# Two-layer crystal-graph convolution: gated edge messages, mean aggregation, batch norm, residuals

A Trainium2 kernel in raw Bass, and a series of changes to it. Each change is traced through the code, then its result is given.

The tensor engine builds per-node source and target tables through `make`, five 128-row blocks per unit, and the scalar and vector engines copy them out of `ps` so that the sync engine can store them to DRAM. For destination-sorted edges each layer runs over groups of 1024 edges in `run_groups`: source rows are gathered, gates and softplus are formed on the scalar and vector engines, and one-hot matmuls total the messages over 64-node windows, which the vector engine adds to `sums`. In layer 0 the neighbour counts are inverted, `spread_inverse` spreads them over the partitions into `ps` banks in 512-column chunks, and `take_inverse` copies each chunk to `inverse`. `update_nodes` then combines `sums`, `inverse` and the batch-norm terms into `hT`, one 640-column unit at a time. All order between engines comes from semaphores, chiefly `inverse_made`, `inverse_taken`, `nodes_updated`, `unit_made` and the per-slot `rows_landed`.

## The inputs

The reference program's inputs, by name, type and shape:

~~~text
x: float32 [3125, 128]
src: int32 [103125]
dst: int32 [103125]
edge_attr_64: float32 [103125, 64]
L0_gnn_Wf1: float32 [320, 128]
L0_gnn_bf1: float32 [128]
L0_gnn_Ws1: float32 [320, 128]
L0_gnn_bs1: float32 [128]
L0_gnn_gamma1: float32 [128]
L0_gnn_beta1: float32 [128]
L0_gnn_rmean1: float32 [128]
L0_gnn_rvar1: float32 [128]
L0_gnn_Wf2: float32 [320, 128]
L0_gnn_bf2: float32 [128]
L0_gnn_Ws2: float32 [320, 128]
L0_gnn_bs2: float32 [128]
L0_gnn_gamma2: float32 [128]
L0_gnn_beta2: float32 [128]
L0_gnn_rmean2: float32 [128]
L0_gnn_rvar2: float32 [128]
~~~

## The kernel

This version passes the check below. Parts that the changes do not touch are left out, as marked.

~~~python
from contextlib import ExitStack
import concourse.bass as bass
from concourse import mybir
F32 = mybir.dt.float32
I32 = mybir.dt.int32
ALU = mybir.AluOpType
ACT = mybir.ActivationFunctionType
AX_X = mybir.AxisListType.X
P = 128
WINDOW = 64
GROUP = 8
QUAD = 4
QUADS = GROUP // QUAD
UNIT = 5
BANK = 512
EPS = 1e-5
LAYERS = 2
def edge_groups(edges):
    return -(-edges // (P * GROUP))
def padded_nodes(nodes):
    return -(-(nodes + WINDOW + 1) // (P * UNIT)) * P * UNIT
def cgconv_kernel(nc, nodes, edges, x_rows, x_cols, src_cols, dst_cols, dst_row, edge_feats, w_src, w_dst,
                  w_edge, bias, params, out):
    F = x_rows.shape[1]
    FE = edge_feats.shape[0]
    C = 2 * F
    NODES = x_rows.shape[0]
    BLOCKS = NODES // P
    UNITS = BLOCKS // UNIT
    UCOLS = UNIT * P
    GROUPS = dst_cols.shape[1] // GROUP
    TILES = GROUPS * GROUP
    QN = GROUPS * QUADS
    GE = GROUP * P
    QC = QUAD * C
    CHUNKS = [(c, min(BANK, NODES - c)) for c in range(0, NODES, BANK)]
    NCH = len(CHUNKS)
    assert F == P and FE + WINDOW == P and GROUPS > 3
    source_table = [nc.dram_tensor(f"source_table{l}", (NODES, C), F32).ap() for l in range(LAYERS)]
    target_table = [nc.dram_tensor(f"target_table{l}", (NODES, C), F32).ap() for l in range(LAYERS)]
    with ExitStack() as ctx:
        def sb(name, shape, dt=F32):
            return ctx.enter_context(nc.sbuf_tensor(name, shape, dt))
        def sem(name):
            return ctx.enter_context(nc.semaphore(name))
# ... lines 46 to 56 left out
        rstd = sb("rstd", [P, BLOCKS])
        wsrc = sb("wsrc", [P, LAYERS, C])
        wdst = sb("wdst", [P, LAYERS, C])
        biasb = sb("biasb", [P, LAYERS, C])
        par = sb("par", [P, LAYERS, 4])
        spread = sb("spread", [P, LAYERS])
        scale = sb("scale", [P, LAYERS])
        shift = sb("shift", [P, LAYERS])
        meanscale = sb("meanscale", [P, LAYERS])
        right = sb("right", [P, LAYERS, 2, C])
        ident = sb("ident", [P, P])
        ones = sb("ones", [P, P])
# ... lines 69 to 80 left out
        left = sb("left", [P, 2, GE])
        dst_b = sb("dst_b", [WINDOW, 2, GE], I32)
        src_i = sb("src_i", [P, 2, GROUP], I32)
        gathered = sb("gathered", [P, 4, QC])
        z = sb("z", [P, 4, QC])
        soft = sb("soft", [P, 4, QC])
        message = sb("message", [P, 4, QUAD * F])
        onehot = sb("onehot", [P, 2, GROUP * WINDOW])
        slot_i = sb("slot_i", [P, 2], I32)
        all_onehot = rows[:, :, :].rearrange("p b f -> p (b f)")
        ps = ctx.enter_context(nc.psum_tensor("ps", [P, 8 * BANK], F32))
        Z_AT = [0, QC]
        SUM_AT = [4 * BANK, 5 * BANK]
        CNT_AT = [6 * BANK, 7 * BANK]
        UNIT_AT = [0, 3 * BANK]
        INVERSE_SLOTS = 4
        x_landed = [sem(f"x_landed{u}") for u in range(UNITS)]
        xT_landed = sem("xT_landed")
        targets_landed = sem("targets_landed")
        source_weights_landed = sem("source_weights_landed")
        weights_landed = sem("weights_landed")
        params_landed = sem("params_landed")
        filled = sem("filled")
        constants_ready = sem("constants_ready")
        stats_ready = sem("stats_ready")
        moments_ready = sem("moments_ready")
        deviation_ready = sem("deviation_ready")
        rstd_ready = sem("rstd_ready")
        normed = sem("normed")
        weights_ready = sem("weights_ready")
        spread_done = sem("spread_done")
# ... lines 112 to 159 left out
        PLAN = [("t", 0, 0)]
# ... lines 161 to 165 left out
        def takes(eng_kind, item):
            return sum((k == "d") == (eng_kind == "dve") for k, *_ in PLAN[:PLAN.index(item) + 1])
        USES = [-(-GROUPS // 2), GROUPS // 2]
        def landings(layer, q, i):
            return i + (layer * USES[q] + 1)
        LAST_GROUP = GROUPS - 1
        SPARE = TILES - -(-edges // P)
        LAST_SLOT = 2 * (LAST_GROUP % 2) + 1
        assert SPARE < QUAD
        def rows_value(layer, q, h, i):
            value = landings(layer, q, i) * 16 * QUAD
            if 2 * q + h == LAST_SLOT:
                last = isinstance(i, int) and 2 * i + q == LAST_GROUP
                value = value - 16 * SPARE * (layer + last)
            return value
        def table_unit(table, u):
            return table[u * UCOLS:(u + 1) * UCOLS, :].rearrange("(k p) c -> p k c", p=P)
        def wait_taken(eng, item):
            kind = "dve" if item[0] == "d" else "act"
            eng.wait_ge(dve_took if kind == "dve" else act_took, takes(kind, item))
        def stage_total(layer, s):
            return 16 * (layer + 1) * len(range(s, UNITS, 2))
        def stage(table, u):
            ring = gathered if table == 0 else z
            flat = ring[:, :, :].rearrange("p s c -> p (s c)")
            at = (u % 2) * UNIT * C
            return flat[:, at:at + UNIT * C].rearrange("p (k c) -> p k c", c=C)
        def stage_wait(eng, layer, table, u):
            before = layer * len(range(u % 2, UNITS, 2)) + u // 2
            if before:
                eng.wait_ge(stage_stored[table][u % 2], 16 * before)
        def run_groups(eng, step, ahead):
            peel = 2 + ahead // 2 * 2
            last = peel + (GROUPS - 1 - peel) // 2 * 2
            for g in range(peel):
                step(g, g % 2, g // 2)
            with eng.Fori(peel // 2, last // 2) as i:
                step(2 * i, 0, i)
                step(2 * i + 1, 1, i)
            for g in range(last, GROUPS + ahead):
                step(g, g % 2, g // 2)
        def is_sorted(eng):
            eng.wait_ge(flag_ready, 1)
            return eng.value_load(sorted_flag[0:1, 0:1], min_val=0, max_val=1)
        @block.sync
        def _(sp):
# ... lines 212 to 220 left out
            sp.dma_start(biasb[:, :, :], bias.rearrange("l c -> (l c)").rearrange("(a l c) -> a l c", a=1, l=LAYERS)
                         .broadcast_to([P, LAYERS, C])).then_inc(weights_landed, 16)
            def store_table(layer, table, dram):
                for u in range(UNITS):
                    wait_taken(sp, ("sd"[table], layer, u))
                    sp.dma_start(table_unit(dram, u), stage(table, u)).then_inc(stage_stored[table][u % 2], 16)
            def load_edges(layer, g, q, i):
# ... lines 228 to 240 left out
                sp.dma_start(dst_b[:, q, :],
                             dst_row[bass.ds(g * GE, GE)].rearrange("(a e) -> a e", a=1)
                             .broadcast_to([WINDOW, GE])).then_inc(dst_landed[q], 16)
                sp.dma_start(left[WINDOW:P, q, :], edge_feats[:, bass.ds(g * GE, GE)])\
                    .then_inc(feats_landed[q], 16)
            def load_window(layer, g, q):
                first = sp.value_load(dst_i[0:1, bass.ds(g * GROUP, 1)], min_val=0, max_val=nodes - 1)
                sp.dma_start(right[0:WINDOW, layer, q, :], target_table[layer][bass.ds(first, WINDOW), :])\
                    .then_inc(window_landed[q], 16)
            def group_loads(layer):
                def step(g, q, i):
                    if not (isinstance(g, int) and g < 2):
                        load_edges(layer, g, q, i)
                    load_window(layer, g, q)
                return step
            def target_stored(layer):
                store_table(layer, 1, target_table[layer])
                for s in range(2):
                    sp.wait_ge(stage_stored[1][s], stage_total(layer, s))
            def general_loads(layer):
                with sp.Fori(0, TILES) as t:
                    T = t + layer * TILES
                    sp.wait_ge(g_added, T * NCH + 1)
                    sp.sem_inc(loads_open, 1)
                    sp.dma_start(slot_i[:, 0:1], src_cols[:, bass.ds(t, 1)],
                                 allow_slow_non_contiguous=True).then_inc(g_loaded, 16)
                    sp.dma_start(slot_i[:, 1:2], dst_cols[:, bass.ds(t, 1)],
                                 allow_slow_non_contiguous=True).then_inc(g_loaded, 16)
                    sp.dma_start(left[WINDOW:P, 0, 0:P], edge_feats[:, bass.ds(t * P, P)])\
                        .then_inc(g_loaded, 16)
            sp.wait_ge(targets_landed, 16)
            flag = None
            for layer in range(LAYERS):
                store_table(layer, 0, source_table[layer])
                if flag is None:
                    flag = is_sorted(sp)
                with sp.If(flag == 1):
                    if layer == 0:
                        load_edges(layer, 0, 0, 0)
                        load_edges(layer, 1, 1, 0)
                    target_stored(layer)
                    run_groups(sp, group_loads(layer), 0)
                    if layer + 1 < LAYERS:
                        load_edges(layer + 1, 0, 0, 0)
                        load_edges(layer + 1, 1, 1, 0)
                    else:
                        sp.sem_inc(loads_open, 1)
                with sp.Else():
                    target_stored(layer)
                    general_loads(layer)
                if layer == 0:
                    sp.dma_start(xT[:, :], x_cols).then_inc(xT_landed, 16)
            for u in range(UNITS):
                sp.wait_ge(nodes_updated, UNITS * LAYERS + u + 1)
                sp.dma_start(out[:, u * UCOLS:(u + 1) * UCOLS], hT[:, u * UCOLS:(u + 1) * UCOLS])\
                    .then_inc(out_stored, 16)
            sp.wait_ge(out_stored, 16 * UNITS)
        @block.gpsimd
        def _(pool):
            nc.gpsimd.memset(eps[:, :], EPS).then_inc(constants_ready, 1)
            nc.gpsimd.memset(ones[:, :], 1.0).then_inc(constants_ready, 1)
            nc.gpsimd.memset(ident[:, :], 0.0).then_inc(filled, 1)
            pool.wait_ge(filled, 1)
            nc.gpsimd.affine_select(out=ident[:, :], in_=ident[:, :], compare_op=ALU.not_equal, fill=1.0,
                                    base=0, pattern=[[-1, P]], channel_multiplier=1)\
                .then_inc(constants_ready, 1)
            nc.gpsimd.iota(part_id[:, :], [[0, 1]], base=0, channel_multiplier=1,
                           allow_small_or_imprecise_dtypes=True).then_inc(constants_ready, 1)
            nc.gpsimd.iota(node_ids[:, :], [[1, NODES]], base=0, channel_multiplier=0,
                           allow_small_or_imprecise_dtypes=True).then_inc(constants_ready, 1)
            nc.gpsimd.memset(counts[:, :], 0.0).then_inc(constants_ready, 1)
            nc.gpsimd.memset(sums[:, :], 0.0).then_inc(g_added, 1)
            def gathers(layer):
                def step(g, q, i):
                    pool.wait_ge(src_landed[q], 16 * landings(layer, q, i))
                    for h in range(QUADS):
                        n = g * QUADS + h + layer * QN
                        slot = 2 * q + h
                        if not (isinstance(n, int) and n < 4):
                            pool.wait_ge(z_added, n - 3)
                        pool.sem_inc(gather_open, 1)
                        last = isinstance(g, int) and g == LAST_GROUP and h == QUADS - 1
                        for k in range(QUAD - SPARE * last):
                            t = h * QUAD + k
                            pool.indirect_dma_start(
                                out=gathered[:, slot, k * C:(k + 1) * C], out_offset=None,
                                in_=source_table[layer],
                                in_offset=bass.IndirectOffsetOnAxis(ap=src_i[:, q, t:t + 1], axis=0))\
                                .then_inc(rows_landed[slot], 16)
                return step
            def general_gathers(layer):
                with pool.Fori(0, TILES) as t:
                    T = t + layer * TILES
                    pool.wait_ge(g_loaded, (T + 1) * 48)
                    pool.sem_inc(g_open, 1)
                    for k, table in enumerate((source_table, target_table)):
                        pool.indirect_dma_start(
                            out=gathered[:, 0, k * C:(k + 1) * C], out_offset=None, in_=table[layer],
                            in_offset=bass.IndirectOffsetOnAxis(ap=slot_i[:, k:k + 1], axis=0))\
                            .then_inc(g_rows, 16)
            flag = None
            for layer in range(LAYERS):
                if layer:
                    pool.wait_ge(update_half, layer * UNITS)
                    nc.gpsimd.memset(sums[:, :], 0.0).then_inc(cleared, 1)
                for s in range(2):
                    pool.wait_ge(stage_stored[0][s], stage_total(layer, s))
                if flag is None:
                    flag = is_sorted(pool)
                with pool.If(flag == 1):
                    run_groups(pool, gathers(layer), 0)
                with pool.Else():
                    general_gathers(layer)
        @block.scalar
        def _(act):
            act.dma_start(par[:, :, :], params).then_inc(params_landed, 16)
            act.dma_start(wsrc[:, :, :], w_src.rearrange("l p c -> p l c")).then_inc(source_weights_landed, 16)
            act.wait_ge(params_landed, 16)
            act.wait_ge(constants_ready, 1)
            nc.scalar.activation(spread[:, :], par[:, :, 3], ACT.Sqrt, bias=eps[:, 0:1]).then_inc(spread_done, 1)
            def take_rows(u):
                act.wait_ge(unit_made, PLAN.index(("t", 0, u)) + 1)
                at = UNIT_AT[PLAN.index(("t", 0, u)) % 2]
                nc.scalar.activation(hT[:, u * UCOLS:(u + 1) * UCOLS], ps[:, at:at + UCOLS], ACT.Relu)\
                    .then_inc(act_took, 1)
            for u in range(UNITS):
                act.wait_ge(moments_ready, (u + 1) * UNIT)
                blocks = slice(u * UNIT, (u + 1) * UNIT)
                nc.scalar.activation(deviation[:, blocks], moments[:, blocks, 1], ACT.Sqrt, bias=eps[:, 0:1])\
                    .then_inc(deviation_ready, 1)
            nc.scalar.preload_act_table_set("natural_log_exp_and_others")
            def take_source(layer, u):
                i = PLAN.index(("s", layer, u))
                act.wait_ge(unit_made, i + 1)
                stage_wait(act, layer, 0, u)
                at = UNIT_AT[i % 2]
                nc.scalar.activation(stage(0, u), ps[:, at:at + UNIT * C].rearrange("p (k c) -> p k c", c=C),
                                     ACT.Copy).then_inc(act_took, 1)
            def softplus_gates(layer):
                def gate(n, s):
                    act.wait_ge(soft_ready, n + 1)
                    half = soft[:, s, :].rearrange("p (t c) -> p t c", c=C)[:, :, 0:F]
                    nc.scalar.activation(half, half, ACT.Exp, scale=-1.0).then_inc(gates_ready, 1)
                def step(g, q, i):
                    for h in range(QUADS):
                        n = g * QUADS + h + layer * QN
                        s = 2 * q + h
                        if not (isinstance(g, int) and g >= GROUPS):
                            act.wait_ge(z_added, n + 1)
                            if not (isinstance(n, int) and n < 4):
                                act.wait_ge(messages_ready, n - 3)
                            nc.scalar.activation(soft[:, s, :], z[:, s, :], ACT.Abs).then_inc(act_step, 1)
                            act.wait_ge(act_step, 2 * n + 1)
                            nc.scalar.activation(soft[:, s, :], soft[:, s, :], ACT.Exp, scale=-1.0)\
                                .then_inc(act_step, 1)
                            act.wait_ge(act_step, 2 * n + 2)
                            nc.scalar.activation(soft[:, s, :], soft[:, s, :], ACT.Ln, bias=1.0)\
                                .then_inc(logs_ready, 1)
                            if not (isinstance(g, int) and g == 0 and h == 0):
                                gate(n - 1, (s - 1) % 4)
                        elif g == GROUPS and h == 0:
                            gate(n - 1, (s - 1) % 4)
                return step
            def general_softplus(layer):
                with act.Fori(0, TILES) as t:
                    T = t + layer * TILES
                    act.wait_ge(g_dve, T * 5 + 2)
                    nc.scalar.activation(soft[:, 0, 0:C], z[:, 1, 0:C], ACT.Abs).then_inc(g_act, 1)
                    act.wait_ge(g_act, T * 4 + 1)
                    nc.scalar.activation(soft[:, 0, 0:C], soft[:, 0, 0:C], ACT.Exp, scale=-1.0).then_inc(g_act, 1)
                    act.wait_ge(g_act, T * 4 + 2)
                    nc.scalar.activation(soft[:, 0, 0:C], soft[:, 0, 0:C], ACT.Ln, bias=1.0).then_inc(g_act, 1)
                    act.wait_ge(g_dve, T * 5 + 4)
                    nc.scalar.activation(soft[:, 0, 0:F], soft[:, 0, 0:F], ACT.Exp, scale=-1.0).then_inc(g_act, 1)
            def take_inverse():
                for c, (at, width) in enumerate(CHUNKS):
                    act.wait_ge(inverse_made, c + 1)
                    bank = c % INVERSE_SLOTS * BANK
                    nc.scalar.activation(inverse[:, at:at + width], ps[:, bank:bank + width], ACT.Copy)\
                        .then_inc(inverse_taken, 1)
            flag = None
            for layer in range(LAYERS):
                for kind, l, u in PLAN:
                    if l == layer and kind == "t":
                        take_rows(u)
                    elif l == layer and kind == "s":
                        take_source(layer, u)
                if flag is None:
                    flag = is_sorted(act)
                with act.If(flag == 1):
                    run_groups(act, softplus_gates(layer), 1)
                with act.Else():
                    general_softplus(layer)
                if layer == 0:
                    take_inverse()
        @block.vector
        def _(dve):
            def row_moments(u):
                dve.wait_ge(x_landed[u], 16)
                for b in range(u * UNIT, (u + 1) * UNIT):
                    nc.vector.bn_stats(stats[:, b, :], rows[:, b, :]).then_inc(stats_ready, 1)
                for b in range(u * UNIT, (u + 1) * UNIT):
                    dve.wait_ge(stats_ready, b + 1)
                    nc.vector.bn_aggr(moments[:, b, :], stats[:, b, :]).then_inc(moments_ready, 1)
            def norm_rows(u):
                dve.wait_ge(deviation_ready, u + 1)
                blocks = slice(u * UNIT, (u + 1) * UNIT)
                nc.vector.reciprocal(rstd[:, blocks], deviation[:, blocks]).then_inc(rstd_ready, 1)
                dve.wait_ge(rstd_ready, u + 1)
                for b in range(u * UNIT, (u + 1) * UNIT):
                    nc.vector.tensor_scalar(rows[:, b, :], rows[:, b, :], moments[:, b, 0:1], rstd[:, b:b + 1],
                                            ALU.subtract, ALU.mult).then_inc(normed, 1)
            row_moments(0)
            for u in range(1, UNITS):
                row_moments(u)
                norm_rows(u - 1)
                if u == 1:
                    dve.wait_ge(source_weights_landed, 16)
                    nc.vector.tensor_scalar(wsrc[:, :, 0:F], wsrc[:, :, 0:F], -1.0, None, ALU.mult)\
                        .then_inc(weights_ready, 1)
            norm_rows(UNITS - 1)
            dve.wait_ge(targets_landed, 16)
            nc.vector.tensor_copy(dst_f[:, :], dst_i[:, :]).then_inc(base_step, 1)
            nc.vector.tensor_copy(base_row[0:1, :], dst_i[0:1, 0:TILES:GROUP]).then_inc(base_row_ready, 1)
            dve.wait_ge(base_spread, 1)
            nc.vector.tensor_copy(base[:, :], ps[:, CNT_AT[1]:CNT_AT[1] + GROUPS]).then_inc(base_step, 1)
            dve.wait_ge(base_step, 2)
            dve.wait_ge(constants_ready, 6)
# ... lines 469 to 501 left out
            def take_target(layer):
                for u in range(UNITS):
                    i = PLAN.index(("d", layer, u))
                    dve.wait_ge(unit_made, i + 1)
                    stage_wait(dve, layer, 1, u)
                    at = UNIT_AT[i % 2]
                    nc.vector.tensor_tensor(stage(1, u),
                                            ps[:, at:at + UNIT * C].rearrange("p (k c) -> p k c", c=C),
                                            biasb[:, layer, :].unsqueeze(1).broadcast_to([P, UNIT, C]),
                                            ALU.add).then_inc(dve_took, 1)
            def invert_counts():
                dve.wait_ge(counts_turned, 1)
                nc.vector.tensor_scalar(inverse_rows[:, :], ps[:, CNT_AT[0]:CNT_AT[0] + BLOCKS], 1.0, None, ALU.max)\
                    .then_inc(inverse_step, 1)
                dve.wait_ge(inverse_step, 1)
                nc.vector.reciprocal(inverse_rows[:, :], inverse_rows[:, :]).then_inc(inverse_step, 1)
            def messages(layer):
                def spread_targets(g, q, i):
                    dve.wait_ge(dst_landed[q], 16 * landings(layer, q, i))
                    if not (isinstance(g, int) and g < 2):
                        dve.wait_ge(z_ready, (g - 1) * QUADS + layer * QN)
                    nc.vector.tensor_scalar(left[0:WINDOW, q, :], dst_b[:, q, :],
                                            window_ids[0:WINDOW, bass.ds(g, 1)], None, ALU.is_equal)\
                        .then_inc(spread_ready, 1)
                def add_rows(n, k, s):
                    dve.wait_ge(z_ready, n + 1)
                    dve.wait_ge(rows_landed[s], k)
                    at = Z_AT[s % 2]
                    nc.vector.tensor_tensor(z[:, s, :], ps[:, at:at + QC], gathered[:, s, :], ALU.add)\
                        .then_inc(z_added, 1)
                def softplus(n, s):
                    dve.wait_ge(logs_ready, n + 1)
                    nc.vector.scalar_tensor_tensor(out=soft[:, s, :], in0=z[:, s, :], scalar=0.0,
                                                   in1=soft[:, s, :], op0=ALU.max, op1=ALU.add)\
                        .then_inc(soft_ready, 1)
                def product(n, s, early):
                    dve.wait_ge(gates_ready, n + 1)
                    if not early:
                        dve.wait_ge(quads_summed, n - 3)
                    halves = soft[:, s, :].rearrange("p (t c) -> p t c", c=C)
                    nc.vector.tensor_tensor(message[:, s, :].rearrange("p (t f) -> p t f", f=F),
                                            halves[:, :, 0:F], halves[:, :, F:C], ALU.mult)\
                        .then_inc(messages_ready, 1)
                def edge_onehot(g, q):
                    if not (isinstance(g, int) and g < 2):
                        dve.wait_ge(quads_summed, (g - 1) * QUADS + layer * QN)
                    nc.vector.tensor_tensor(
                        onehot[:, q, :].rearrange("p (t w) -> p t w", w=WINDOW),
                        node_ids[:, 0:WINDOW].unsqueeze(1).broadcast_to([P, GROUP, WINDOW]),
                        dst_rel[:, bass.ds(g * GROUP, GROUP)].unsqueeze(2).broadcast_to([P, GROUP, WINDOW]),
                        ALU.is_equal).then_inc(onehot_ready, 1)
                def add_sums(g, q):
                    first = dve.value_load(dst_i[0:1, bass.ds(g * GROUP, 1)], min_val=0, max_val=nodes - 1)
                    dve.wait_ge(quads_summed, (g + 1) * QUADS + layer * QN)
                    if isinstance(g, int) and g + layer == 0:
                        dve.wait_ge(g_added, 1)
                    else:
                        dve.wait_ge(sums_added, g + layer * GROUPS)
                    win = sums[:, bass.ds(first, WINDOW)]
                    nc.vector.tensor_tensor(win, win, ps[:, SUM_AT[q]:SUM_AT[q] + WINDOW], ALU.add)\
                        .then_inc(sums_added, 1)
                def add_counts(g, q):
                    first = dve.value_load(dst_i[0:1, bass.ds(g * GROUP, 1)], min_val=0, max_val=nodes - 1)
                    dve.wait_ge(group_counted, g + 1)
                    if not (isinstance(g, int) and g == 0):
                        dve.wait_ge(counts_added, g)
                    win = counts[:, bass.ds(first, WINDOW)]
                    nc.vector.tensor_tensor(win, win, ps[:, CNT_AT[q]:CNT_AT[q] + WINDOW], ALU.add)\
                        .then_inc(counts_added, 1)
# ... lines 571 to 597 left out
            def general_messages(layer):
                dve.wait_ge(constants_ready, 6)
                with dve.Fori(0, TILES) as t:
                    T = t + layer * TILES
                    dve.wait_ge(g_z, T + 1)
                    dve.wait_ge(g_rows, (T + 1) * 32)
                    nc.vector.tensor_tensor(z[:, 0, 0:C], ps[:, 0:C], gathered[:, 0, 0:C], ALU.add)\
                        .then_inc(g_dve, 1)
                    dve.wait_ge(g_dve, T * 5 + 1)
# ... lines 607 to 615 left out
                    nc.vector.tensor_tensor(message[:, 0, 0:F], soft[:, 0, 0:F], soft[:, 0, F:C], ALU.mult)\
                        .then_inc(g_dve, 1)
                    for c, (at, width) in enumerate(CHUNKS):
                        dve.wait_ge(g_chunk, T * NCH + c + 1)
                        if layer == 0:
                            nc.vector.tensor_tensor(counts[:, at:at + width], counts[:, at:at + width],
                                                    ps[:, CNT_AT[0]:CNT_AT[0] + width], ALU.add)
                        nc.vector.tensor_tensor(sums[:, at:at + width], sums[:, at:at + width],
                                                ps[:, SUM_AT[0]:SUM_AT[0] + width], ALU.add)\
                            .then_inc(g_added, 1)
                    dve.wait_ge(g_added, (T + 1) * NCH + 1)
            def update_nodes(layer):
                for u in range(UNITS):
                    cols = slice(u * UCOLS, (u + 1) * UCOLS)
                    i = layer * UNITS + u
                    if layer == 0:
                        dve.wait_ge(inverse_taken, -(-(u + 1) * UCOLS // BANK))
                    nc.vector.scalar_tensor_tensor(out=update[:, u % 2, :], in0=sums[:, cols],
                                                   scalar=scale[:, layer:layer + 1], in1=inverse[:, cols],
                                                   op0=ALU.mult, op1=ALU.mult).then_inc(update_half, 1)
                    dve.wait_ge(update_half, i + 1)
                    nc.vector.scalar_tensor_tensor(out=hT[:, cols], in0=update[:, u % 2, :],
                                                   scalar=shift[:, layer:layer + 1], in1=hT[:, cols],
                                                   op0=ALU.add, op1=ALU.add).then_inc(nodes_updated, 1)
            flag = None
            for layer in range(LAYERS):
                take_target(layer)
                if layer == 0:
                    batch_norms()
                if layer == LAYERS - 1:
                    dve.wait_ge(nodes_updated, UNITS * layer)
                    dve.wait_ge(xT_landed, 16)
                    for u in range(UNITS):
                        cols = slice(u * UCOLS, (u + 1) * UCOLS)
                        nc.vector.tensor_tensor(hT[:, cols], hT[:, cols], xT[:, cols], ALU.add)\
                            .then_inc(nodes_updated, 1)
                    dve.wait_ge(nodes_updated, UNITS * (layer + 1))
                    dve.wait_ge(cleared, layer)
                if flag is None:
# ... lines 655 to 657 left out
                with dve.If(flag == 1):
                    run_groups(dve, messages(layer), 2)
                    dve.wait_ge(sums_added, (layer + 1) * GROUPS)
                with dve.Else():
                    general_messages(layer)
                    dve.wait_ge(g_added, (layer + 1) * TILES * NCH + 1)
                    if layer == 0:
                        invert_counts()
                update_nodes(layer)
        @block.tensor
        def _(pe):
            def make(i):
                kind, layer, u = PLAN[i]
                if i >= 2:
                    wait_taken(pe, PLAN[i - 2])
                at = UNIT_AT[i % 2]
                if kind == "t":
                    pe.wait_ge(normed, (u + 1) * UNIT)
                elif layer:
                    pe.wait_ge(nodes_updated, (layer - 1) * UNITS + u + 1)
                else:
                    wait_taken(pe, ("t", 0, u))
                for k in range(UNIT):
                    b = u * UNIT + k
                    if kind == "t":
                        last = nc.tensor.transpose(ps[:, at + k * P:at + (k + 1) * P], rows[:, b, :], ident[:, :])
                    else:
                        last = nc.tensor.matmul(ps[:, at + k * C:at + (k + 1) * C], hT[:, b * P:(b + 1) * P],
                                                (wsrc if kind == "s" else wdst)[:, layer, :],
                                                start=True, stop=True)
                last.then_inc(unit_made, 1)
            def index_products():
                pe.wait_ge(base_row_ready, 1)
                nc.tensor.matmul(ps[:, CNT_AT[1]:CNT_AT[1] + GROUPS], ones[0:1, :], base_row[0:1, :],
                                 start=True, stop=True).then_inc(base_spread, 1)
                pe.wait_ge(in_window_ready, 1)
                nc.tensor.matmul(ps[0:1, CNT_AT[1] + GROUPS:CNT_AT[1] + GROUPS + 1], in_window_n[:, 0:1],
                                 ones[:, 0:1], start=True, stop=True).then_inc(in_window_summed, 1)
            def turn_counts():
                for b in range(BLOCKS):
                    last = nc.tensor.matmul(ps[:, CNT_AT[0] + b:CNT_AT[0] + b + 1],
                                            counts[0:1, b * P:(b + 1) * P], ones[0:1, 0:1], start=True, stop=True)
                last.then_inc(counts_turned, 1)
            def spread_inverse(chunks):
                pe.wait_ge(inverse_step, 2)
                for c in chunks:
                    if c >= INVERSE_SLOTS:
                        pe.wait_ge(inverse_taken, c - INVERSE_SLOTS + 1)
                    at, width = CHUNKS[c]
                    bank = c % INVERSE_SLOTS * BANK
                    for k in range(0, width, P):
                        b = (at + k) // P
                        last = nc.tensor.matmul(ps[:, bank + k:bank + k + P],
                                                inverse_rows[:, b:b + 1].broadcast_to([P, P]),
                                                ident[:, :], start=True, stop=True)
                    last.then_inc(inverse_made, 1)
            def products(layer):
                def multiply(g, q, i, h):
                    n = g * QUADS + h + layer * QN
                    if h == 0:
                        pe.wait_ge(feats_landed[q], 16 * landings(layer, q, i))
                        pe.wait_ge(window_landed[q], 16 * landings(layer, q, i))
                        pe.wait_ge(spread_ready, g + (layer * GROUPS + 1))
                    if not (isinstance(n, int) and n < 2):
                        pe.wait_ge(z_added, n - 1)
                    for k in range(QUAD):
                        e = (h * QUAD + k) * P
                        last = nc.tensor.matmul(ps[:, Z_AT[h] + k * C:Z_AT[h] + (k + 1) * C],
                                                left[:, q, e:e + P], right[:, layer, q, :],
                                                start=True, stop=True)
                    last.then_inc(z_ready, 1)
                def add_up(g, q, h):
                    n = g * QUADS + h + layer * QN
                    s = 2 * q + h
                    pe.wait_ge(messages_ready, n + 1)
                    if h == 0:
                        pe.wait_ge(onehot_ready, g + (layer * GROUPS + 1))
                        if not (isinstance(g, int) and g + layer * GROUPS < 2):
                            pe.wait_ge(sums_added, g + (layer * GROUPS - 1))
                    for k in range(QUAD):
                        t = h * QUAD + k
                        hot = onehot[:, q, t * WINDOW:(t + 1) * WINDOW]
                        last = nc.tensor.matmul(ps[:, SUM_AT[q]:SUM_AT[q] + WINDOW],
                                                message[:, s, k * F:(k + 1) * F], hot,
                                                start=(t == 0), stop=(t == GROUP - 1))
                    last.then_inc(quads_summed, 1)
                def count(g, q):
                    pe.wait_ge(onehot_ready, g + 1)
                    if not (isinstance(g, int) and g < 2):
                        pe.wait_ge(counts_added, g - 1)
                    for t in range(GROUP):
                        last = nc.tensor.matmul(ps[:, CNT_AT[q]:CNT_AT[q] + WINDOW], ones[:, :],
                                                onehot[:, q, t * WINDOW:(t + 1) * WINDOW],
                                                start=(t == 0), stop=(t == GROUP - 1))
                    last.then_inc(group_counted, 1)
                def step(g, q, i):
                    known = isinstance(g, int)
                    if layer == 0 and known and g == GROUPS:
                        count(g - 1, 1 - q)
                        pe.wait_ge(counts_added, GROUPS)
                        turn_counts()
                    for h in range(QUADS):
                        if not (known and g >= GROUPS):
                            multiply(g, q, i, h)
                            if layer == 0 and h == 1 and not (known and g < 1):
                                count(g - 1, 1 - q)
                        if not (known and g < 2):
                            add_up(g - 2, q, h)
                    if layer == 0 and known and g == GROUPS:
                        pe.wait_ge(z_added, QN)
                        spread_inverse(range(min(NCH, INVERSE_SLOTS)))
                return step
            def general_products(layer):
                with pe.Fori(0, TILES) as t:
                    T = t + layer * TILES
                    pe.wait_ge(g_loaded, (T + 1) * 48)
                    nc.tensor.matmul(ps[:, 0:C], left[WINDOW:P, 0, 0:P], right[WINDOW:P, layer, 0, :],
                                     start=True, stop=True).then_inc(g_z, 1)
                    pe.wait_ge(g_dve, (T + 1) * 5)
                    for c, (at, width) in enumerate(CHUNKS):
                        pe.wait_ge(g_added, T * NCH + (c + 1))
                        if layer == 0:
                            nc.tensor.matmul(ps[:, CNT_AT[0]:CNT_AT[0] + width], ones[:, :],
                                             all_onehot[:, at:at + width], start=True, stop=True)
                        nc.tensor.matmul(ps[:, SUM_AT[0]:SUM_AT[0] + width], message[:, 0, 0:F],
                                         all_onehot[:, at:at + width], start=True, stop=True)\
                            .then_inc(g_chunk, 1)
            pe.wait_ge(constants_ready, 3)
            flag = None
            for layer in range(LAYERS):
                for i, (kind, l, u) in enumerate(PLAN):
                    if l == layer:
                        if layer == 0 and kind == "s" and u == 0:
                            pe.wait_ge(weights_ready, 1)
                        if layer == 0 and kind == "d" and u == 0:
                            index_products()
                            pe.wait_ge(weights_ready, 4)
                        make(i)
                for item in PLAN:
                    if item[1] == layer and item[0] != "t" and item[2] == UNITS - 1:
                        wait_taken(pe, item)
                if flag is None:
                    flag = is_sorted(pe)
                with pe.If(flag == 1):
                    run_groups(pe, products(layer), 2)
                    if layer == 0:
                        spread_inverse(range(min(NCH, INVERSE_SLOTS), NCH))
                with pe.Else():
                    general_products(layer)
                    if layer == 0:
                        pe.wait_ge(g_added, TILES * NCH + 1)
                        turn_counts()
                        spread_inverse(range(NCH))
                if layer == 0:
                    pe.wait_ge(inverse_taken, NCH)
def laid_out(x, src, dst, edge_attr_64, weights):
    import numpy as np
    nodes, edges = x.shape[0], src.shape[0]
    NN, TILES = padded_nodes(nodes), edge_groups(edges) * GROUP
    x_rows = np.zeros((NN, x.shape[1]), x.dtype)
    x_rows[:nodes] = x
    s = np.zeros((TILES * P,), np.int32)
    s[:edges] = src
    d = np.full((TILES * P,), NN - 1, np.int32)
    d[:edges] = dst
    e = np.zeros((edge_attr_64.shape[1], TILES * P), edge_attr_64.dtype)
    e[:, :edges] = edge_attr_64.T
    F = x.shape[1]
    w = [np.concatenate([weights[f"Wf{l}"], weights[f"Ws{l}"]], axis=1) for l in (1, 2)]
    return {
        "x_rows": x_rows,
        "x_cols": np.ascontiguousarray(x_rows.T),
        "src_cols": np.ascontiguousarray(s.reshape(TILES, P).T),
        "dst_cols": np.ascontiguousarray(d.reshape(TILES, P).T),
        "dst_row": d,
        "edge_feats": e,
        "w_src": np.stack([m[F:2 * F] for m in w]),
        "w_dst": np.stack([m[:F] for m in w]),
        "w_edge": np.stack([m[2 * F:] for m in w]),
        "bias": np.stack([np.concatenate([weights[f"bf{l}"], weights[f"bs{l}"]]) for l in (1, 2)]),
        "params": np.ascontiguousarray(np.stack(
            [np.stack([weights[f"{n}{l}"] for n in ("gamma", "beta", "rmean", "rvar")], axis=1) for l in (1, 2)],
            axis=1)),
    }
def kernel(**inputs):
# ... lines 843 to 850 left out
    args = {n: nc.dram_tensor(n, v.shape, mybir.dt.from_np(v.dtype), kind="ExternalInput").ap()
            for n, v in arrays.items()}
    out = nc.dram_tensor("out", arrays["x_cols"].shape, F32, kind="ExternalOutput").ap()
# ... lines 854 to 857 left out
~~~

## The check

Each version is built for the chip and then run in the instruction-level simulator with its race detector on. The run must end, and the outputs must be finite and agree with the reference within bounds. A version can fail by a data race (a PSUM bank conflict among them), a semaphore race, a deadlock, NaN or inf, wrong values, a read of memory that it has not written, or a refusal by the build. The simulator fills memory that was never written with NaN and refuses most reads of bytes that still belong to an earlier tile.

## Change 1, to the kernel above

~~~diff
--- before.py
+++ after.py
@@ -808,8 +808,6 @@
                         pe.wait_ge(g_added, TILES * NCH + 1)
                         turn_counts()
                         spread_inverse(range(NCH))
-                if layer == 0:
-                    pe.wait_ge(inverse_taken, NCH)
 def laid_out(x, src, dst, edge_attr_64, weights):
     import numpy as np
     nodes, edges = x.shape[0], src.shape[0]
~~~

The change removes the tensor engine's wait for `inverse_taken` to reach `NCH` at the end of layer 0. Two things are to be checked: whether the `nodes_updated` and `wait_taken` waits in `make` keep layer 1's first writes to `ps` behind every `take_inverse` read of the same banks, and whether layer 1's reads of `inverse` in `update_nodes` stay ordered after all of its writes.

`take_inverse` copies chunk `c` out of bank `c % 4`. The waits in `spread_inverse` end, for `c = NCH - 1`, at `NCH - 4` copies, so the last copy out of each bank is not awaited there. In `make`, `wait_taken(pe, PLAN[i - 2])` for layer 1's first two items names layer 0 items, taken before `take_inverse` starts. For units 0 and 1 the `nodes_updated` wait is 1 or 2, and `-(-(u + 1) * UCOLS // BANK)` with 640 and 512 turns that into 2 or 3 copies.

Of these two items one uses `UNIT_AT[1]`, `3 * BANK`, and writes bank 3. The last chunk of that bank is copy number 4 or later, and at least number `NCH - 3`. The tensor engine has waited for at most 3 copies through `nodes_updated` and for `NCH - 4` in `spread_inverse`, so not for that one. Its matmul and the scalar engine's read are unordered in one bank, the collision that the Trainium skill's PSUM page forbids.

Layer 0's last unit makes the vector engine wait for `NCH` copies before layer 1's `update_nodes`, so the reads of `inverse` stay ordered.

Verdict: it fails with a data race.

Result: the version failed with a data race.

~~~text
PsumBankConflict: PSUM bank conflict (core 0): PE WRITE(ps) and the earlier Activation READ(ps) both use PSUM bank 3, partitions 0-31, and nothing orders them: the earlier instruction is Activation instruction #830 and engine PE is only synchronized with Activation instructions through #829. Two engines may not access one 2048-byte PSUM bank within the same 32-partition quadrant at the same time, reads included and whether or not their bytes overlap (here partitions 0-127 on Activation and 0-127 on PE): the bank is one single-ported RAM per partition and the hardware does not arbitrate. On trn2 the NEFF runs to completion and NRT reports TRAINIUM_NC_ERROR_TYPE_PSUM_COLLISION (NRT_EXEC_COMPLETED_WITH_ERR, code 1004), a colliding read can return corrupted data and a colliding Activation or DVE write is mostly dropped; measured for every pairing of a PE write, an Activation read or write and a DVE read or write in one block, clean across quadrants and across banks. Order the two with a semaphore wait, or put them on different banks. (neuron-cc's scheduler fences such pairs, in a pass concourse does not run; Tile serializes the accesses to each PSUM bank.)
[cut]
~~~

## Change 2, to the kernel above

~~~diff
--- before.py
+++ after.py
@@ -413,10 +413,10 @@
                     act.wait_ge(g_dve, T * 5 + 4)
                     nc.scalar.activation(soft[:, 0, 0:F], soft[:, 0, 0:F], ACT.Exp, scale=-1.0).then_inc(g_act, 1)
             def take_inverse():
-                for c, (at, width) in enumerate(CHUNKS):
-                    act.wait_ge(inverse_made, c + 1)
-                    bank = c % INVERSE_SLOTS * BANK
-                    nc.scalar.activation(inverse[:, at:at + width], ps[:, bank:bank + width], ACT.Copy)\
+                for u in range(UNITS):
+                    act.wait_ge(inverse_made, u + 1)
+                    at = u % INVERSE_SLOTS * UCOLS
+                    nc.scalar.activation(inverse[:, u * UCOLS:(u + 1) * UCOLS], ps[:, at:at + UCOLS], ACT.Copy)\
                         .then_inc(inverse_taken, 1)
             flag = None
             for layer in range(LAYERS):
~~~

The change makes `take_inverse` copy one unit of `UCOLS` columns per step, over `UNITS` steps, where it copied one entry of `CHUNKS`. Two things are to be checked: whether the `ps` columns read after each `inverse_made` wait are those that `spread_inverse` has filled by that count, and whether `inverse_taken` still reaches every value that `spread_inverse`, `update_nodes` and the tensor engine wait for.

`spread_inverse` still walks `CHUNKS`: it fills one 512-column bank per step and raises `inverse_made` once, on the chunk's last matmul. A count of 1 therefore covers `ps` columns 0 to 511. The new `take_inverse` waits at `u = 0` for a count of 1 and then reads `ps[:, at:at + UCOLS]`, columns 0 to 639. Columns 512 to 639 lie in bank 1 and belong to chunk 1, which only count 2 announces. Chunk 1 is below `INVERSE_SLOTS`, so the tensor engine writes it with no wait on the scalar engine. Read and matmul share bank 1 unordered, which the Trainium skill's PSUM page calls a collision, and the columns may not be written yet.

`inverse_taken` now ends at `UNITS`. `NCH` is 640 * `UNITS` / 512 rounded up, which is larger, yet the last unit of `update_nodes` and `pe.wait_ge(inverse_taken, NCH)` both wait for `NCH`. That is a second fault, a stall. It shows only after every copy has run, while the race stands at the first copy.

Verdict: it fails with a data race.

Result: the version failed with a data race.

~~~text
PsumBankConflict: PSUM bank conflict (core 0): Activation READ(ps) and the earlier PE WRITE(ps) both use PSUM bank 1, partitions 0-31, and nothing orders them: the earlier instruction is PE instruction #2526 and engine Activation is only synchronized with PE instructions through #2522. Two engines may not access one 2048-byte PSUM bank within the same 32-partition quadrant at the same time, reads included and whether or not their bytes overlap (here partitions 0-127 on PE and 0-127 on Activation): the bank is one single-ported RAM per partition and the hardware does not arbitrate. On trn2 the NEFF runs to completion and NRT reports TRAINIUM_NC_ERROR_TYPE_PSUM_COLLISION (NRT_EXEC_COMPLETED_WITH_ERR, code 1004), a colliding read can return corrupted data and a colliding Activation or DVE write is mostly dropped; measured for every pairing of a PE write, an Activation read or write and a DVE read or write in one block, clean across quadrants and across banks. Order the two with a semaphore wait, or put them on different banks. (neuron-cc's scheduler fences such pairs, in a pass concourse does not run; Tile serializes the accesses to each PSUM bank.)
[cut]
~~~

## Change 3, to the kernel above

~~~diff
--- before.py
+++ after.py
@@ -93,7 +93,7 @@
         SUM_AT = [4 * BANK, 5 * BANK]
         CNT_AT = [6 * BANK, 7 * BANK]
         UNIT_AT = [0, 3 * BANK]
-        INVERSE_SLOTS = 4
+        INVERSE_SLOTS = 4 * BANK // UCOLS
         x_landed = [sem(f"x_landed{u}") for u in range(UNITS)]
         xT_landed = sem("xT_landed")
         targets_landed = sem("targets_landed")
~~~

The change computes `INVERSE_SLOTS` as `4 * BANK // UCOLS` instead of setting it to 4. Two things are to be checked: whether `spread_inverse` and `take_inverse` still agree on the bank of each chunk, with the `inverse_taken` wait protecting each reuse, and whether the two `spread_inverse` calls of the sorted path still cover every chunk once without waiting for a copy that comes later.

`4 * BANK // UCOLS` is 2048 // 640 = 3. Both `spread_inverse` and `take_inverse` compute `c % INVERSE_SLOTS * BANK` from this one name, so chunk `c` is written to and read from the same bank, one of 0, 1 and 2. `inverse_made` still counts one per chunk, and copy `c` waits for `c + 1`. From `c = 3` on, the tensor engine waits for `c - 2` copies, which is through chunk `c - 3`, the previous tenant of that bank. Each reuse is protected.

The call in `step` takes `range(min(NCH, INVERSE_SLOTS))`, chunks 0 to 2, after `pe.wait_ge(z_added, QN)` has emptied the banks of their products. It never waits for `inverse_taken`. The call after `run_groups` starts where the first stopped and ends at `NCH`, so each chunk is made once. Its wait at chunk `c` needs the copy of chunk `c - 3`, already made. The scalar engine's remaining gates depend on no later chunk. `pe.wait_ge(inverse_taken, NCH)` still closes layer 0, so layer 1's writes follow every copy.

Verdict: it passes the check.

Result: the version passed the check.
